# A change to a kernel

A Trainium2 kernel in raw Bass. Each change is traced through the code before it is run; then its result is given, and at the end why.

## The inputs

From the reference program:

~~~python
kernel_name = 'mk_vit_tower_postln_d1_tok_img768_r4_d5e3ba'
~~~

The reference program's inputs, by name, type and shape:

~~~text
x: float32 [64, 3, 96, 96]
L0_tok_W: float32 [192, 768]
L0_tok_b: float32 [192]
L0_attn_w_qkv: float32 [192, 576]
L0_attn_w_proj: float32 [192, 192]
L0_attn_b_proj: float32 [192]
L0_attn_temperature: float32 [12, 1, 1]
L0_ffn_input_ids: int32 [1, 512]
L0_ffn_gate_w: float32 [192, 8]
L0_ffn_gate_bias: float32 [8]
L0_ffn_w1: float32 [8, 192, 768]
L0_ffn_w2: float32 [8, 768, 192]
L0_ffn_w3: float32 [8, 192, 768]
L0_ffn_w1s: float32 [192, 768]
L0_ffn_w2s: float32 [768, 192]
L0_ffn_w3s: float32 [192, 768]
~~~

## The kernel

This version passes the check below. Parts that the changes do not touch are left out, as marked.

~~~python
from contextlib import ExitStack
import numpy as np
import concourse.bass as bass
from concourse import mybir
ALU = mybir.AluOpType
ACT = mybir.ActivationFunctionType
AX = mybir.AxisListType
F32 = mybir.dt.float32
F16 = mybir.dt.float16
I32 = mybir.dt.int32
IMAGES, CHAN, SIDE, PATCH = 64, 3, 96, 16
GRID = SIDE // PATCH
# ... lines 13 to 28 left out
E, I = 8, 768
# ... lines 30 to 53 left out
ROUTE_G = 20
ROUTE_GS = 9
def _columns(fields):
    at, out = 0, {}
    for name, width in fields:
        out[name] = (at, at + width)
        at += width
    return out, at
PAR, PAR_W = _columns([
    ("wtok", KI * C), ("wq", 2 * 2 * RT), ("wk", 2 * 2 * RT), ("wv", 2 * C), ("wproj", 2 * C),
    ("btok", 2), ("bproj", 2), ("wgate", 2 * E), ("temp", TRIPLES), ("gbias", E)])
CON, CON_W = _columns([
    ("ident", 128), ("before", XT), ("eye", N), ("qmask", HH), ("omask", HH), ("rank8", E),
    ("steps", SHT), ("tileno", RTILES), ("upto", E * E), ("below", E * E)])
def build_program(nc, xT, params, consts, w_all, out, xbuf, dbuf, ybuf, rbuf):
    ctx = ExitStack()
    def sb(name, shape, dt=F32):
        return ctx.enter_context(nc.sbuf_tensor(name, shape, dt))
    def sem(name):
        return ctx.enter_context(nc.semaphore(name))
    with ctx:
        W16 = sb("W16", [128, (E + 1) * WF], F16)
        stage = sb("stage", [128, STW])
# ... lines 77 to 90 stand in the diff
        rtop = sb("rtop", [TM, 2, GTILES])
        rout = sb("rout", [TM, GTILES, 3, E])
        ones16 = sb("ones16", [128, XT], F16)
        before16 = sb("before16", [128, XT], F16)
        both = sb("both", [128, SHT * E], F16)
        pos = sb("pos", [XT, 2, SHT], I32)
        wgt = sb("wgt", [XT, 2, SHT])
        fstats = sb("fstats", [128, SHT, 6])
        fmv = sb("fmv", [128, SHT, 2])
        fve = sb("fve", [128, SHT])
        frs = sb("frs", [128, SHT])
        A_SIZES = [("xin", (128, KI, GT)), ("hT", (HC, 2, G, 64)), ("qblk", (RT, 2, G, ROWS)), ("kT", (RT, 2, GT)),
                   ("h0b", (HC, 2, GT)), ("vv", (128, 4, C)), ("S0", (ROWS, 16, 64)), ("S1", (ROWS, 16, 64)),
                   ("PT0", (128, 2, TRIPLES * ROWS)), ("PT1", (128, 2, TRIPLES * ROWS)), ("oT", (RT, 2, GT)),
                   ("tmask", (ROWS, 2, 2, N)), ("h1T", (HC, GTILES, 2, TM)), ("smax", (ROWS, 2, 16)),
                   ("ssum", (ROWS, 2, 16)), ("h1g", (TM, GTILES, C)), ("stats", (TM, GTILES, 6)),
                   ("mv", (TM, GTILES, 2)), ("veps", (TM, GTILES)), ("rstd", (TM, GTILES)), ("ntemp", (ROWS, TRIPLES))]
        arena_w = sum(int(np.prod(s[1:])) for _, s in A_SIZES)
        B_FROM = sum(int(np.prod(dict(A_SIZES)[n][1:])) for n in ("xin", "hT", "qblk", "kT", "h0b"))
        arena = sb("arena", [128, max(arena_w, B_FROM + 2 * SHT * C)])
        def view(v, shape):
            if len(shape) == 1:
                return v
# ... lines 114 to 126 left out
        S, PT = [A["S0"], A["S1"]], [A["PT0"], A["PT1"]]
        smax, ssum, h1g, stats, mv, veps, rstd, ntemp = (A[n] for n in ("smax", "ssum", "h1g", "stats", "mv", "veps",
                                                                        "rstd", "ntemp"))
        def over(name, offset, shape, dt=F32):
            n = int(np.prod(shape)) * (2 if dt == F16 else 4) // 4
            v = arena[:, a_at[name] + offset:a_at[name] + offset + n]
            return view(v.bitcast(F16) if dt == F16 else v, shape)
        xt = over("xin", 0, (2, 2 * C1))
        xT16 = over("xin", 4 * C1, (2, 2, 2, XT), F16)
        sg = over("hT", 0, (I,))
        up = over("qblk", 0, (I,))
        hh = over("qblk", I, (I,))
        yy = over("kT", 0, (2, C))
        hhT = over("kT", 2 * C, (2, IC, XT), F16)
        h1 = over("vv", 0, (SHT, C))
        acc = over("vv", SHT * C, (SHT, C))
        assert a_at["vv"] == B_FROM and 2 * C + IC * XT <= a_at["vv"] - a_at["kT"]
        FS = STW // (2 * C)
        fin = view(stage[:, 0:FS * 2 * C], (FS, 2, C))
        SE = SHT * E
        def routing(at, *shape):
            return view(par[:, at:at + int(np.prod(shape))], shape)
        R3 = routing(0, SHT, 3, E)
        own_at = 3 * SE
# ... lines 151 to 156 stand in the diff
        def K(name):
            a, b = CON[name]
            return con[:, a:b]
        wtok = P("wtok").rearrange("p (c n) -> p c n", c=KI)
        wq = P("wq").rearrange("p (c t n) -> p c t n", c=2, t=2)
        wk = P("wk").rearrange("p (c t n) -> p c t n", c=2, t=2)
        wv = P("wv").rearrange("p (c n) -> p c n", c=2)
        wproj = P("wproj").rearrange("p (t n) -> p t n", t=2)
        wgate = P("wgate").rearrange("p (c n) -> p c n", c=2)
        ident = K("ident")
        s_par = sem("params_in")
        s_xin = sem("group_in")
        s_zero = sem("zeroed")
        s_zfill = sem("dispatch_zeroed")
        s_tok = sem("tok_done")
        s_hT = sem("hT_ready")
        s_h0b = sem("h0b_ready")
        s_qk = sem("qk_done")
        s_q = sem("q_ready")
        s_k = sem("k_ready")
        s_vd = sem("v_done")
        s_v = sem("v_ready")
# ... lines 179 to 194 left out
        s_hTd = sem("h1T_done")
# ... lines 196 to 204 left out
        s_wm = sem("weights_row_squares")
        s_wM = sem("weights_squares")
        s_wst = sem("weights_scale_steps")
        s_ws = sem("weights_scale")
# ... lines 209 to 235 left out
        s_yd = sem("y_done")
# ... lines 237 to 247 left out
        def wait_apart(eng, signal, count):
            count = count if isinstance(count, int) else eng.compute_val(count)
            eng.wait_ge(s_par, 32)
            eng.wait_ge(signal, count)
# ... lines 252 to 267 left out
        COUNT_AT = 3
        WEIGHTS_AT = COUNT_AT + 2
# ... lines 270 to 273 left out
        def _(sp):
            def load_group(g):
                sp.dma_start(xin, xT[:, :, bass.ds(g * GT, GT)].rearrange("c p n -> p c n")).then_inc(s_xin, 16)
            def load_main(e):
                sp.dma_start(stage[:, MAIN:STW], w_all[bass.ds(e, 1), :, MAIN:STW]
                             .rearrange("o p n -> p (o n)")).then_inc(s_win[0], 16)
            def load_tail(e):
                sp.dma_start(stage[:, TAIL:MAIN], w_all[bass.ds(e, 1), :, TAIL:MAIN]
                             .rearrange("o p n -> p (o n)")).then_inc(s_win[1], 16)
            def zero_rows(tile, tiles):
                sp.dma_start(dbuf[bass.ds(tile * XT, tiles * XT), :].rearrange("(t p) n -> p t n", p=128),
                             zero.rearrange("p (o n) -> p o n", o=1).to_broadcast([128, tiles, C])
                             ).then_inc(s_zfill, 16)
            def store_group(g):
                sp.wait_ge(s_h1, g * GTILES + GTILES)
                sp.dma_start(xbuf[bass.ds(g * GT, GT), :].rearrange("(t p) n -> p t n", p=TM),
                             h1g).then_inc(s_h1o, 16)
            def store_choice(g):
                sp.wait_ge(s_rc, g + 1)
                sp.dma_start(rbuf[bass.ds(g * GT, GT), :].rearrange("(t p) n -> p t n", p=TM),
# ... lines 294 to 321 left out
            def load_x(buf, row, b):
                sp.dma_start(xt[:, b, 0:C], buf[bass.ds(row, XT), :]).then_inc(s_xl[b], 16)
                sp.dma_start(xt[:, b, C:2 * C1], buf[bass.ds(row, XT), C1:C]).then_inc(s_xl[b], 16)
# ... lines 325 to 358 left out
            def store_y(i, b):
                sp.wait_ge(s_y, i + 1)
                sp.dma_start(ybuf[bass.ds((i - SH1) * XT, XT), :], yy[:, b, :]).then_inc(s_yo[b], 16)
# ... lines 362 to 374 left out
        def _(pe):
            def embed(g, mt):
# ... lines 377 to 381 left out
                def chunk(c):
                    if c == 0:
                        wait()
                    m = pe.matmul(bank[mt][0:HC, 0:GT], wtok[:, c, mt * HC:(mt + 1) * HC], xin[:, c, :],
# ... lines 386 to 389 left out
            def project(g, x):
                if x == 0:
                    pe.wait_ge(s_hT, g * 2 + 2)
                elif not first(g):
                    pe.wait_ge(s_sm, g * 2)
                w, b0 = ((wq, 0), (wk, 6))[x]
                for tp in range(2):
                    for c in range(2):
                        m = pe.matmul(bank[b0 + tp][0:RT, 0:GT], w[0:HC, c, tp, :], hT[:, c, :, 0:N],
                                      start=(c == 0), stop=(c == 1))
                    m.then_inc(s_qk, 1)
            def values(g):
                pe.wait_ge(s_q, g * 2 + 2)
                for half in range(2):
                    for pair in range(2):
                        at = half * 4 + pair * 2
                        for c in range(2):
                            st = hT[:, c, at:at + 2, :].rearrange("p r m -> p (r m)")
                            m = pe.matmul(bank[half][:, pair * C:(pair + 1) * C], st, wv[0:HC, c, :],
                                          start=(c == 0), stop=(c == 1))
                    m.then_inc(s_vd, 1)
            def scores(g, h, between=None):
                if h == 0:
                    pe.wait_ge(s_q, g * 2 + 2)
                    pe.wait_ge(s_k, g * 2 + 2)
                n = 0
                for tp in range(2):
                    for b in range(4):
                        for j in range(2):
                            im, at = h * 4 + b, (tp * 4 + b) * N
                            m = pe.matmul(bank[4 + 2 * h + j][0:ROWS, at:at + N],
                                          qblk[64 * j:64 * j + 48, tp, im, :],
                                          kT[64 * j:64 * j + 48, tp, im * N:(im + 1) * N], start=True, stop=True)
# ... lines 423 to 428 stand in the diff
                wait_apart(pe, s_pn, g * 2 + h + 1)
                for pair in range(2):
                    for j in range(2):
                        for tp in range(2):
                            at = ((j * 2 + tp) * 2 + pair) * 2
                            src = S[h][:, at:at + 2, :].rearrange("p r m -> p (r m)")
                            m = pe.transpose(bank[2 + pair][:, (tp * 2 + j) * ROWS:(tp * 2 + j + 1) * ROWS],
                                             src, ident[0:ROWS, 0:ROWS])
                    m.then_inc(s_T, 1)
            def heads(g, h):
                pe.wait_ge(s_v, g * 2 + 2)
                if h == 1:
                    pe.wait_ge(s_oT, g * 4 + 2)
                else:
                    pe.wait_ge(s_sm, g * 2 + 1)
                wait_apart(pe, s_PT, g * 4 + 2 * h + 2)
                for r in range(2):
                    for tp in range(2):
                        for pair in range(2):
                            for j in range(2):
                                t = 2 * tp + j
                                at = (tp * 2 + pair) * ROWS
                                wide = 64 if j == 0 else 48
                                m = pe.matmul(bank[4 + r][64 * j:64 * j + wide, at:at + ROWS],
# ... lines 453 to 456 left out
            def proj(g):
                pe.wait_ge(s_oT, g * 4 + 4)
                pe.wait_ge(s_h0b, g + 1)
                for t in range(GTILES):
                    o = bank[6 + t // 2][0:TM, (t % 2) * C:(t % 2 + 1) * C]
                    for tp in range(2):
                        pe.matmul(o, oT[:, tp, t * TM:(t + 1) * TM], wproj[0:RT, tp, :],
                                  start=(tp == 0), stop=False, skip_group_check=True)
                    for c in range(2):
                        m = pe.matmul(o[:, c * HC:(c + 1) * HC], h0b[:, c, t * TM:(t + 1) * TM],
                                      ident[0:HC, 0:HC], start=False, stop=(c == 1), skip_group_check=True)
                    m.then_inc(s_pj, 1)
            def router_T(g, b0=2):
                pe.wait_ge(s_h1, g * GTILES + GTILES)
                for t in range(GTILES):
                    for c in range(2):
                        at = ((t % 2) * 2 + c) * TM
                        m = pe.transpose(bank[b0 + t // 2][0:HC, at:at + TM],
                                         h1g[:, t, c * HC:(c + 1) * HC], ident[0:TM, 0:TM])
                    if t > 0:
                        m.then_inc(s_hTd, 1)
            def router(g, b0=2):
                pe.wait_ge(s_h1T, g * 2 + 2)
                for t in range(GTILES):
                    for c in range(2):
# ... lines 482 to 487 stand in the diff
                o = bank[7][:, 2 * XT:2 * XT + SE + E]
                pe.matmul(o[:, 0:SE], before16[:, :], both[:, :], start=True, stop=False, skip_group_check=True)
                pe.matmul(o[:, SE:], ones16[:, :], both[:, SE - E:], start=False, stop=False, skip_group_check=True)
                for d in range(1, SHT + 1):
                    n = (SHT - d) * E if d > 1 else SE - E
                    if d > 1:
                        n += E
                    m = pe.matmul(o[:, d * E:d * E + n], ones16[:, :], both[:, 0:n], start=False, stop=(d == SHT),
                                  skip_group_check=True)
                m.then_inc(s_cnt, 1)
            def X(i, b):
                pe.wait_ge(s_xl[b], (i - b) * 16 + 32)
                if not first(i):
                    pe.wait_ge(s_xT, i)
                if isinstance(i, int) and i == COUNT_AT + 2:
                    pe.wait_ge(s_cntr, 1)
                for c in range(2):
                    m = pe.transpose(bank[7][:, c * XT:(c + 1) * XT], xt[:, b, c * C1:(c + 1) * C1], ident)
                m.then_inc(s_xd, 1)
            def U(i, b, off):
                pe.wait_ge(s_xT, i + 1)
                for n in range(2):
                    for k in range(2):
                        if not first(i):
                            pe.wait_ge(s_sg if k == 0 else s_up, i * 2 + n - 1)
                        col = k * I + n * (I // 2)
                        parts = ((0, 0, MAIN), (0, 0, MAIN_LO), (1, 0, MAIN), (0, 1, TAIL), (1, 1, TAIL))
                        for z, (lo, tail, at) in enumerate(parts):
                            m = pe.matmul(bank[2 * k + n][:, 0:I // 2], xT16[:, b, lo, tail, :],
                                          W16[:, bass.ds(off + at + col, I // 2)],
                                          start=(z == 0), stop=(z == len(parts) - 1))
                        m.then_inc(s_ud, 1)
            def H(i):
                for q in range(2):
                    pe.wait_ge(s_h, i * 2 + q + 1)
                    for c in range(3):
# ... lines 524 to 533 stand in the diff
                                      start=(ic == 0 and z == 0), stop=(ic == IC - 1 and z == 2))
                m.then_inc(s_yd, 1)
            def shared(i):
# ... lines 537 to 543 stand in the diff
                    X(i + 1, 1 - b)
# ... lines 545 to 551 stand in the diff
                put = embed(0, mt)
                for c in range(KI):
                    put(c)
            project(0, 0)
            project(0, 1)
            values(0)
            def group(g, start=False, last=False):
                scores(g, 0, None if last else embed(g + 1, 0))
                if not start:
                    router_T(g - 1)
                scores(g, 1, None if last else embed(g + 1, 1))
                if not start:
                    router(g - 1)
                    pe.wait_ge(s_lgr, g)
                probsT(g, 0)
                if not last:
                    project(g + 1, 0)
                heads(g, 0)
                probsT(g, 1)
                if not last:
                    project(g + 1, 1)
                heads(g, 1)
                if not last:
                    values(g + 1)
                    pe.wait_ge(s_k, g * 2 + 4)
                else:
                    X(0, 0)
                    pe.wait_ge(s_xT, 1)
                proj(g)
            group(0, start=True)
            with pe.Fori(1, GROUPS - 1) as g:
                group(g)
            group(GROUPS - 1, last=True)
            U(0, 0, 0)
            router_T(GROUPS - 1, 4)
            X(1, 1)
# ... lines 588 to 594 stand in the diff
            step(SH1, 0, shared, expert_of)
            tiles_from(pe, SH1 + 1, SH2, lambda i, b: step(i, b, expert_of, expert_of))
            step(SH2, SH2 % 2, expert_of, shared)
            tiles_from(pe, SH2 + 1, ALLT - 1, lambda i, b: step(i, b, shared, shared))
            step(ALLT - 1, (ALLT - 1) % 2, shared, shared, more=False)
            H(ALLT - 1)
            D(ALLT - 1, 0)
        @block.scalar
        def _(act):
            AC = nc.scalar
            def hT_out(g):
                if not first(g):
                    act.wait_ge(s_h0b, g)
                for mt in range(2):
                    act.wait_ge(s_tok, g * 2 + mt + 1)
                    AC.activation(hT[:, mt, :, 0:N], bank[mt][0:HC, 0:GT].rearrange("p (b n) -> p b n", b=G),
                                  ACT.Identity, bias=P("btok")[0:HC, mt:mt + 1]).then_inc(s_hT, 1)
            def k_out(g):
                for tp in range(2):
                    act.wait_ge(s_qk, g * 4 + 3 + tp)
                    AC.copy(kT[:, tp, :], bank[6 + tp][0:RT, 0:GT]).then_inc(s_k, 1)
            def v_out(g):
                for half in range(2):
                    act.wait_ge(s_vd, g * 2 + half + 1)
                    AC.copy(vv[:, half * 2:half * 2 + 2, :],
                            bank[half][:, 0:2 * C].rearrange("p (a n) -> p a n", a=2)).then_inc(s_v, 1)
# ... lines 621 to 623 left out
            def probsT_out(g, h):
                for pair in range(2):
                    act.wait_ge(s_T, g * 4 + h * 2 + pair + 1)
                    AC.copy(PT[h][:, pair, :], bank[2 + pair][:, 0:TRIPLES * ROWS]).then_inc(s_PT, 1)
            def h1T_out(g, b0=2):
                act.wait_ge(s_hTd, g * 2 + 1)
                AC.copy(h1T[:, 0:2, :, :], bank[b0][0:HC, 0:4 * TM]
                        .rearrange("p (t c n) -> p t c n", t=2, c=2)).then_inc(s_h1T, 1)
                act.wait_ge(s_hTd, g * 2 + 2)
                AC.copy(h1T[:, 2, :, :], bank[b0 + 1][0:HC, 0:2 * TM]
                        .rearrange("p (c n) -> p c n", c=2)).then_inc(s_h1T, 1)
            def logits_out(g, b0=2):
# ... lines 636 to 638 left out
                src = bank[b0 + 1][0:TM, 400:400 + GTILES * E]
# ... lines 640 to 643 left out
            def softplus_ln(g):
                act.wait_ge(s_ra, g * 3 + 2)
                AC.activation(rl[:, 3, :], rl[:, 2, :], ACT.Ln, bias=ones[0:TM, 0:1]).then_inc(s_ra, 1)
            def weights_hi(e, parts=(0, 1)):
                wait_apart(act, s_ws, e + 1)
                for part in parts:
                    a, b = ((MAIN, STW), (TAIL, MAIN))[part]
                    AC.activation(W16[:, bass.ds(e * WF + a, b - a)], stage[:, a:b], ACT.Copy,
                                  scale=wscale[:, 0:1]).then_inc(s_whi, 1)
            def weights_squares(e):
                for i, (a, b) in enumerate(((MAIN, STW), (TAIL, MAIN))):
                    wait_apart(act, s_win[i], e * 16 + 16)
                    AC.activation(W16[:, bass.ds(e * WF + a, b - a)], stage[:, a:b], ACT.Square,
                                  accum_out=wsq[:, i:i + 1]).then_inc(s_wm, 1)
# ... lines 658 to 676 left out
            def scale(i, c):
                if isinstance(i, int) and (i < SH1 or i >= SH2):
                    return shc[:, c:c + 1]
                return sct[:, c, bass.ds(i - SH1, 1)]
            def x_hi(i, b):
                act.wait_ge(s_xd, i + 1)
                AC.activation(xT16[:, b, 0, :, :], bank[7][:, 0:2 * XT].rearrange("p (c n) -> p c n", c=2),
                              ACT.Copy, scale=XS).then_inc(s_xh, 1)
            def silu(i, col):
                for n in range(2):
# ... lines 687 to 689 left out
                    AC.activation(sg[:, n * (I // 2):(n + 1) * (I // 2)], bank[n][:, 0:I // 2], ACT.Silu,
                                  scale=col).then_inc(s_sg, 1)
            def h_hi(i, col):
                for q in range(2):
                    wait_apart(act, s_hd, i * 2 + q + 1)
                    AC.activation(hhT[:, 0, q * 3:q * 3 + 3, :], bank[4 + q][:, 0:3 * XT]
                                  .rearrange("p (c n) -> p c n", c=3), ACT.Copy, scale=col).then_inc(s_hhi, 1)
            def y_out(i, b, reused=True):
                if reused:
                    act.wait_ge(s_yo[b], (i - (SH1 + b)) * 8)
                wait_apart(act, s_yd, i + 1)
                AC.activation(yy[:, b, :], bank[6][:, 0:C], ACT.Copy, scale=scale(i, Y_S)).then_inc(s_y, 1)
            def step(i, b, prev, cur, more=True):
                h_hi(i - 1, scale(i - 1, H_S) if prev else shc[:, H_S:H_S + 1])
                if more:
                    x_hi(i + 1, 1 - b)
                silu(i, scale(i, SILU_S) if cur else shc[:, SILU_S:SILU_S + 1])
# ... lines 707 to 727 left out
            for i in range(2, WEIGHTS_AT):
                if i == COUNT_AT:
# ... lines 730 to 745 left out
            step(ALLT - 1, (ALLT - 1) % 2, False, False, more=False)
            h_hi(ALLT - 1, shc[:, H_S:H_S + 1])
        @block.vector
        def _(dve):
            V = nc.vector
            def q_out(g):
                for tp in range(2):
                    dve.wait_ge(s_qk, g * 4 + 1 + tp)
                    src = bank[tp][0:RT, 0:GT].rearrange("p (b o n) -> p b o n", b=G, o=1).to_broadcast([RT, G, HH, N])
# ... lines 755 to 757 left out
            def mask_max(g, h):
                dve.wait_ge(s_S, g * 2 + h + 1)
                s = S[h][:, :, 0:N]
                for j in range(2):
                    m = V.tensor_tensor(S[h][:, j * 8:j * 8 + 8, 0:N].rearrange("p (t b) m -> p t b m", t=2),
                                        bank[4 + 2 * h + j][0:ROWS, 0:8 * N].rearrange("p (t b m) -> p t b m", t=2, b=4),
# ... lines 764 to 771 left out
            def sums(g, h):
                dve.wait_ge(s_ex, g * 2 + h + 1)
                V.tensor_reduce(ssum[:, h, :], S[h][:, :, 0:N], AX.X, ALU.add).then_inc(s_su, 1)
                dve.wait_ge(s_su, g * 2 + h + 1)
                V.reciprocal(ssum[:, h, :], ssum[:, h, :]).then_inc(s_sr, 1)
            def heads_out(g, h, between=lambda: None):
                for r in range(2):
                    dve.wait_ge(s_O, g * 4 + h * 2 + r + 1)
                for k in range(HH):
                    for r in range(2):
                        src = bank[4 + r][0:RT, 0:4 * ROWS].rearrange("p (t a x) -> p t a x", t=2, a=2)[:, :, :, k * N:(k + 1) * N]
# ... lines 783 to 787 left out
                        else:
                            dve.wait_ge(s_ext, g * 8 + h * 4 + (k - 1) * 2 + r + 1)
                            V.scalar_tensor_tensor(out=dst, in0=src, scalar=msk, in1=dst, op0=ALU.mult,
                                                   op1=ALU.add).then_inc(s_ext if k < HH - 1 else s_oT, 1)
                        between()
            def norm(g, between):
                for t in range(GTILES):
                    dve.wait_ge(s_pj, g * GTILES + min(2 * (t // 2) + 2, GTILES))
                    V.bn_stats(stats[:, t, :], bank[6 + t // 2][0:TM, (t % 2) * C:(t % 2 + 1) * C]).then_inc(s_st, 1)
# ... lines 797 to 802 left out
                V.tensor_scalar(veps, mv[:, :, 1], EPS, None, ALU.add).then_inc(s_var, 1)
# ... lines 804 to 808 left out
                for t in range(GTILES):
                    V.tensor_scalar(h1g[:, t, :], bank[6 + t // 2][0:TM, (t % 2) * C:(t % 2 + 1) * C],
                                    mv[:, t, 0:1], rstd[:, t:t + 1], ALU.subtract, ALU.mult).then_inc(s_h1, 1)
            def choice(g):
# ... lines 813 to 815 left out
                def step(ins):
                    n[0] += 1
                    ins.then_inc(s_rg, 1)
# ... lines 819 to 824 left out
                step(V.tensor_scalar(d, e, 1.0, -1.0, ALU.add, ALU.add))
# ... lines 826 to 830 left out
                step(V.tensor_tensor(d, d, z, ALU.add))
# ... lines 832 to 844 left out
                step(V.tensor_tensor(d, d, z, ALU.add))
                yield
                before()
                step(V.scalar_tensor_tensor(out=sp, in0=rl[:, 0, :], scalar=0.0, in1=d, op0=ALU.max, op1=ALU.add))
# ... lines 849 to 851 left out
                step(V.tensor_tensor(cube(7), rout[:, :, 2, :], over_t(P("gbias")[0:TM]), ALU.add))
                for c in range(2):
                    yield
                    before()
                    step(V.tensor_reduce(rtop[:, 0, :], cube(7), AX.X, ALU.max))
                    yield
                    before()
                    step(V.tensor_tensor(cube(8), cube(7), over_e(rtop[:, 0, :]), ALU.is_equal))
                    yield
                    before()
                    step(V.tensor_tensor(cube(8), cube(8), over_t(K("rank8")[0:TM]), ALU.mult))
                    yield
                    before()
                    step(V.tensor_reduce(rtop[:, 1, :], cube(8), AX.X, ALU.max))
                    yield
                    before()
                    m = V.tensor_tensor(rout[:, :, c, :], cube(8), over_e(rtop[:, 1, :]), ALU.is_equal)
                    if c == 0:
                        step(m)
                        yield
                        before()
                        step(V.scalar_tensor_tensor(out=cube(7), in0=rout[:, :, 0, :], scalar=-BIG, in1=cube(7),
                                                    op0=ALU.mult, op1=ALU.add))
# ... lines 875 to 894 stand in the diff
                V.scalar_tensor_tensor(out=W16[:, bass.ds(e * WF + STW, UPW + DNW)], in0=stage[:, MAIN:STW],
                                       scalar=wscale[:, 0:1], in1=W16[:, bass.ds(e * WF + MAIN, UPW + DNW)],
                                       op0=ALU.mult, op1=ALU.subtract).then_inc(s_wlo, 1)
            def weights_lo_tail(e):
                dve.wait_ge(s_whi, e * 2 + 2)
                tail = W16[C2:128, bass.ds(e * WF + TAIL, UPW)]
                V.scalar_tensor_tensor(out=tail, in0=stage[C2:128, TAIL:MAIN], scalar=wscale[C2:128, 0:1], in1=tail,
                                       op0=ALU.mult, op1=ALU.subtract).then_inc(s_wlo, 1)
            def scale_columns(cols, r, q, done):
                V.tensor_scalar(cols(SILU_S), r, 1.0 / (XS * WS), None, ALU.mult)
                V.tensor_scalar(cols(CLIP_HI), q, LIMIT * XS * WS, None, ALU.mult)
                V.tensor_scalar(cols(CLIP_LO), q, -LIMIT * XS * WS, None, ALU.mult)
                V.tensor_scalar(cols(H_S), r, HS / (XS * WS), None, ALU.mult)
                V.tensor_scalar(cols(Y_S), r, 1.0 / (HS * WS), None, ALU.mult).then_inc(done, 1)
            def group(g, start=False, last=False):
                steps = iter(()) if start else choice(g - 1)
                def between(count=1):
# ... lines 912 to 918 stand in the diff
                weights_lo_main(g)
                between(2)
                heads_out(g, 0)
                between()
                if not last:
                    q_out(g + 1)
                between(2)
                weights_lo_tail(g)
                between(4)
                heads_out(g, 1)
                if last:
                    x_lo(0, 0)
                norm(g, between)
                between(ROUTE_G)
            def scale(i, c):
                return sct[:, c, bass.ds(i - SH1, 1)]
            def x_lo(i, b):
                dve.wait_ge(s_xh, i + 1)
                V.scalar_tensor_tensor(out=xT16[:, b, 1, :, :], in0=bank[7][:, 0:2 * XT].rearrange("p (c n) -> p c n", c=2),
                                       scalar=XS, in1=xT16[:, b, 0, :, :], op0=ALU.mult, op1=ALU.subtract).then_inc(s_xT, 1)
            def h_lo(i, col):
                for q in range(2):
                    dve.wait_ge(s_hhi, i * 2 + q + 1)
                    V.scalar_tensor_tensor(out=hhT[:, 1, q * 3:q * 3 + 3, :], in0=bank[4 + q][:, 0:3 * XT]
# ... lines 943 to 945 left out
            def up_h(i, hi, lo):
                for n in range(2):
                    part = slice(n * (I // 2), (n + 1) * (I // 2))
                    dve.wait_ge(s_ud, i * 4 + 2 * n + 2)
                    V.tensor_scalar(up[:, part], bank[2 + n][:, 0:I // 2], hi, lo, ALU.min, ALU.max).then_inc(s_up, 1)
# ... lines 951 to 954 left out
                    V.scalar_tensor_tensor(out=hh[:, part], in0=sg[:, part], scalar=SILU_LIMIT, in1=up[:, part],
                                           op0=ALU.min, op1=ALU.mult).then_inc(s_h, 1)
            def y_add(i, t):
                dve.wait_ge(s_yd, i + 1)
                V.scalar_tensor_tensor(out=acc[:, bass.ds(t, 1), :].rearrange("p o n -> p (o n)"), in0=bank[6][:, 0:C],
                                       scalar=shc[:, Y_S:Y_S + 1],
                                       in1=h1[:, bass.ds(t, 1), :].rearrange("p o n -> p (o n)"),
                                       op0=ALU.mult, op1=ALU.add).then_inc(s_y, 1)
            def step(i, b, prev, cur, more=True, aside=None):
                h_lo(i - 1, scale(i - 1, H_S) if prev else shc[:, H_S:H_S + 1])
                if more:
                    x_lo(i + 1, 1 - b)
                if aside:
                    aside()
                if cur:
                    up_h(i, scale(i, CLIP_HI), scale(i, CLIP_LO))
                else:
                    up_h(i, shc[:, CLIP_HI:CLIP_HI + 1], shc[:, CLIP_LO:CLIP_LO + 1])
            dve.wait_ge(s_par, 32)
            V.tensor_copy(before16[:, :], K("before"))
            V.tensor_scalar(ntemp, P("temp")[0:ROWS], -1.0, None, ALU.mult).then_inc(s_ntemp, 1)
            dve.wait_ge(s_ntemp, 1)
            for tp in range(2):
                for j in range(2):
                    t = 2 * tp + j
                    V.tensor_scalar(tmask[:, j, tp, :], K("eye")[0:ROWS], ntemp[:, t:t + 1], 1.0,
                                    ALU.mult, ALU.add).then_inc(s_ntemp, 1)
# ... lines 982 to 985 left out
            scale_columns(lambda c: shc[:, c:c + 1], wstat[:, 2:3], wstat[:, 3:4], s_shc)
# ... lines 987 to 1002 left out
            def both_choices():
                dve.wait_ge(s_rin, 16)
                V.tensor_tensor(both[:, :].rearrange("p (k e) -> p k e", k=SHT), chosen[0], chosen[1],
                                ALU.add).then_inc(s_both, 1)
            def positions():
                dve.wait_ge(s_cnt, 1)
                rows = routing(3 * SE, SHT + 1, E)
                V.tensor_copy(rows.rearrange("p k e -> p (k e)"), bank[7][:, 2 * XT:2 * XT + SE + E]).then_inc(s_cntr, 1)
# ... lines 1011 to 1015 left out
                link(V.tensor_reduce(nt, ge, AX.X, ALU.add))
                link(V.tensor_tensor(sq, nt.rearrange("p (o f) -> p o f", o=1).to_broadcast([XT, E, E]),
                                     K("below").rearrange("p (e f) -> p e f", e=E), ALU.mult))
                link(V.tensor_reduce(base, sq, AX.X, ALU.add))
                link(V.tensor_tensor(rows[:, 0:SHT, :], rows[:, 0:SHT, :], over_k(base), ALU.add))
                for c in range(2):
                    link(V.tensor_tensor(cube(2 + c), chosen[c], rows[:, 0:SHT, :], ALU.mult), wait=(c == 1))
                for c in range(2):
                    link(V.tensor_reduce(posf[c], cube(2 + c), AX.X, ALU.add), wait=(c == 1))
# ... lines 1025 to 1027 left out
            def tile_tables():
# ... lines 1029 to 1031 left out
                link(V.tensor_reduce(ends, sq, AX.X, ALU.add))
# ... lines 1033 to 1037 left out
                link(V.tensor_reduce(idx, own, AX.X, ALU.add))
                link(V.tensor_scalar(idx, idx, float(E - 1), None, ALU.min))
                link(V.tensor_scalar(r[0:1], idx[0:1], float(WF), float(WF), ALU.mult, ALU.add))
                link(V.tensor_copy(tile_w[:, :], r[0:1]))
                link(V.tensor_scalar(idx, idx, -1.0, float(E), ALU.mult, ALU.add))
# ... lines 1043 to 1045 left out
                link(V.tensor_reduce(r, hot, AX.X, ALU.add))
                link(V.reciprocal(q, r))
                scale_columns(lambda c: sct[:, c, :], r, q, s_pos)
            def weights_of_choices():
                for c in range(2):
                    link(V.tensor_tensor(cube(4), chosen[c], score, ALU.mult))
                    link(V.tensor_reduce(wgt[:, c, :], cube(4), AX.X, ALU.add))
                link(V.tensor_tensor(posf[0], wgt[:, 0, :], wgt[:, 1, :], ALU.add))
                link(V.tensor_scalar(posf[0], posf[0], 1e-6, None, ALU.max))
                link(V.reciprocal(posf[0], posf[0]))
                for c in range(2):
                    link(V.tensor_tensor(wgt[:, c, :], wgt[:, c, :], posf[0], ALU.mult))
            CLIPS = shc[:, CLIP_HI:CLIP_HI + 1], shc[:, CLIP_LO:CLIP_LO + 1]
            up_h(0, *CLIPS)
            x_lo(1, 1)
            steps = choice(GROUPS - 1)
            def choose(count):
                for _ in range(count):
                    next(steps, None)
            step(1, 1, False, False, aside=lambda: choose(ROUTE_GS))
            dve.wait_ge(s_h1in[0], 16)
            y_add(0, 0)
            step(2, 0, False, False, aside=lambda: choose(ROUTE_G))
            y_add(1, 1)
            for i in range(3, STRAIGHT):
                if i == 6:
                    for q in (1, 2):
                        dve.wait_ge(s_h1in[q], 16)
                step(i, i % 2, False, False)
# ... lines 1075 to 1084 stand in the diff
                elif i == COUNT_AT + 4:
                    tile_tables()
                elif i == COUNT_AT + 5:
                    weights_of_choices()
            def shared(i, b):
                step(i, b, False, False)
                y_add(i - 1, i - 1)
            tiles_from(dve, STRAIGHT, SH1, shared)
            dve.wait_ge(s_pos, 2)
            step(SH1, 0, False, True)
            y_add(SH1 - 1, SH1 - 1)
            tiles_from(dve, SH1 + 1, SH2, lambda i, b: step(i, b, True, True))
            def combine(pair):
                ks = (2 * pair, 2 * pair + 1)
                rows = [acc[:, k, :] for k in ks]
                for k in ks:
                    dve.wait_ge(s_f[k % FS], 32 * (k // FS + 1))
                dve.wait_ge(s_y, ks[1] + 1 if ks[1] < SH1 else ks[1] + 1 + RTILES)
                for c in range(2):
                    for k, row in zip(ks, rows):
                        if c == 1:
                            dve.wait_ge(s_fa, 2 * ks[0] + k % 2 + 1)
                        V.scalar_tensor_tensor(out=row, in0=fin[:, k % FS, c, :], scalar=wgt[:, c, k:k + 1], in1=row,
                                               op0=ALU.mult, op1=ALU.add).then_inc(s_fa, 1)
# ... lines 1109 to 1114 left out
                for q, (lo, hi) in enumerate(BATCHES):
                    if ks[1] == hi - 1:
                        dve.wait_ge(s_fag, hi)
                        V.tensor_scalar(fve[:, lo:hi], fmv[:, lo:hi, 1], EPS, None, ALU.add).then_inc(s_fv, 1)
# ... lines 1119 to 1132 left out
            for i in range(SH2, ALLT):
                step(i, i % 2, i == SH2, False, more=(i < ALLT - 1))
# ... lines 1135 to 1147 left out
        def _(pool):
            PO = nc.gpsimd
            for v, x in ((hT[:, :, :, N:64], 0.0), (S[0][:, :, N:64], 0.0), (S[1][:, :, N:64], 0.0),
                         (zero, 0.0), (ones[:, :], 1.0), (ones16[:, :], 1.0), (phalf[:, :], 0.5), (mhalf[:, :], -0.5)):
                m = PO.memset(v, x)
            m.then_inc(s_zero, 1)
            pool.wait_ge(s_zero, 1)
            pool.wait_ge(s_par, 32)
            def h0b_out(g):
                before = None if first(g) else pool.compute_val(g * GTILES)
                wait_apart(pool, s_hT, g * 2 + 2)
                if before is not None:
                    pool.wait_ge(s_pj, before)
                for mt in range(2):
                    for half in range(2):
                        m = PO.tensor_scalar(
                            h0b[:, mt, half * 4 * N:(half + 1) * 4 * N].rearrange("p (r a n) -> p r a n", r=2, a=2),
                            hT[:, mt, half * 4:half * 4 + 4, 0:N].rearrange("p (a r) n -> p r a n", a=2),
                            P("bproj")[0:HC, mt:mt + 1], None, ALU.add)
                m.then_inc(s_h0b, 1)
            def normalise(g, h):
                pool.wait_ge(s_sr, g * 2 + h + 1)
# ... lines 1170 to 1178 stand in the diff
                    wait_apart(pool, s_rco, g * 16)
                PO.tensor_tensor(rout[:, :, 2, :], rl[:, 6, :].rearrange("p (t e) -> p t e", t=GTILES),
                                 phalf[:, :].rearrange("p (t e) -> p t e", t=GTILES), ALU.pow).then_inc(s_rs, 1)
            def group(g, start=False, last=False):
                normalise(g, 0)
                normalise(g, 1)
                if not start:
                    scores_sqrt(g - 1)
# ... lines 1187 to 1196 stand in the diff
                group(g)
            group(GROUPS - 1, last=True)
            scores_sqrt(GROUPS - 1)
            pool.wait_ge(s_rc, GROUPS)
            PO.dma_start(rbuf[(GROUPS - 1) * GT:TOKENS, :].rearrange("(t p) n -> p t n", p=TM),
                         rout[:, :, :, :].rearrange("p t w e -> p t (w e)")).then_inc(s_rlast, 16)
            pool.wait_ge(s_rlast, 16)
            pool.wait_ge(s_rco, 16 * (GROUPS - 1))
# ... lines 1205 to 1211 stand in the diff
            pool.wait_ge(s_pos, 1)
            for k in range(SHT):
                for c in range(2):
                    PO.indirect_dma_start(dbuf[:, :], bass.IndirectOffsetOnAxis(ap=pos[:, c, k:k + 1], axis=0),
                                          h1[:, k, :], None).then_inc(s_scat, 16)
            def final_rstd(q):
                lo, hi = BATCHES[q]
                pool.wait_ge(s_fv, q + 1)
                PO.tensor_tensor(frs[:, lo:hi], fve[:, lo:hi], mhalf[:, 0:hi - lo], ALU.pow).then_inc(s_fr, 1)
            pool.wait_ge(s_wlo, 2 * (E + 1))
            for b in range(2):
                pool.wait_ge(s_yo[b], 16 * ((RTILES + 1 - b) // 2))
            for k in range(SHT):
                if k >= FS:
                    pool.wait_ge(s_fa, 4 * ((k - FS) // 2) + 4)
                for c in range(2):
                    PO.indirect_dma_start(fin[:, k % FS, c, :], None, ybuf[:, :],
                                          bass.IndirectOffsetOnAxis(ap=pos[:, c, k:k + 1], axis=0)
                                          ).then_inc(s_f[k % FS], 16)
                if k == SHT - 3:
                    final_rstd(0)
            for q in range(1, len(BATCHES)):
# ... lines 1234 to 1248 left out
def kernel(x, L0_tok_W, L0_tok_b, L0_attn_w_qkv, L0_attn_w_proj, L0_attn_b_proj, L0_attn_temperature,
# ... lines 1250 to 1273 left out
    consts = _pack(CON, CON_W, 128, {
        "ident": np.eye(128, dtype=np.float32),
        "before": np.triu(np.ones((XT, XT), np.float32), 1),
# ... lines 1277 to 1282 left out
        "upto": np.broadcast_to(np.tril(np.ones((E, E), np.float32)).reshape(-1), (128, E * E)),
# ... lines 1284 to 1306 left out
~~~

## The check

Each version is built for the chip and then run in the instruction-level simulator with its race detector on. The run must end, and the outputs must be finite and agree with the reference within bounds. A version can fail by a data race, a semaphore race, a deadlock, NaN or inf, wrong values, a read of memory that it has not written, or a refusal by the build. The simulator fills memory that was never written with NaN and refuses most reads of bytes that still belong to an earlier tile.

## Change 1, to the kernel above

~~~diff
--- before.py
+++ after.py
@@ -77,14 +77,13 @@
         par = sb("par", [128, PAR_W])
         con = sb("con", [128, CON_W])
         wsq = sb("wsq", [128, 2])
-        wsum = sb("wsum", [128, 2])
         wstat = sb("wstat", [128, 4])
         wscale = sb("wscale", [128, 1])
         rscale = sb("rscale", [128, E + 1])
         shc = sb("shc", [128, NSC])
         tile_w = sb("tile_w", [1, RTILES], I32)
         sct = sb("sct", [128, NSC, RTILES])
-        ones = sb("ones", [128, 1])
+        ones = sb("ones", [128, 128])
         mhalf = sb("mhalf", [128, 3 * E])
         phalf = sb("phalf", [TM, GTILES * E])
         rl = sb("rl", [TM, 12, GTILES * E])
@@ -151,6 +150,8 @@
         small_at = 9 * SE
         assert small_at + 3 * RTILES + 2 * SHT + 5 * E <= PAR["btok"][0] and RTILES * E <= 3 * SE
         bank = [ctx.enter_context(nc.psum_tensor(f"bank{i}", [128, 512], F32)) for i in range(8)]
+        wtotal = bank[5][:, 500:501]
+        wtotal_last = bank[6][:, 256:257]
         def P(name):
             a, b = PAR[name]
             return par[:, a:b]
@@ -423,6 +424,8 @@
                             n += 1
                             if n == 16:
                                 m.then_inc(s_S, 1)
+                            if h == 0 and n == 14:
+                                weights_sum(g, wtotal)
                             if between and n in EMBED_AFTER:
                                 between(EMBED_AFTER.index(n))
             def probsT(g, h):
@@ -482,6 +485,12 @@
                         m = pe.matmul(bank[b0 + 1][0:TM, 400 + t * E:400 + (t + 1) * E], h1T[:, t, c, :],
                                       wgate[0:HC, c, :], start=(c == 0), stop=(c == 1))
                 m.then_inc(s_lg, 1)
+            def weights_sum(e, o):
+                pe.wait_ge(s_wm, e * 2 + 2)
+                for part in range(2):
+                    m = pe.matmul(o, ones[:, :], wsq[:, part:part + 1], start=(part == 0), stop=(part == 1),
+                                  skip_group_check=True)
+                m.then_inc(s_wM, 1)
             def counts(i):
                 pe.wait_ge(s_both, 1)
                 pe.wait_ge(s_xT, i + 2)
@@ -524,10 +533,12 @@
                         ic = q * 3 + c
                         m = pe.transpose(bank[4 + q][:, c * XT:(c + 1) * XT], hh[:, ic * 128:(ic + 1) * 128], ident)
                     m.then_inc(s_hd, 1)
-            def D(i, off):
+            def D(i, off, summing=False):
                 pe.wait_ge(s_hlo, i * 2 + 2)
                 if not first(i):
                     pe.wait_ge(s_y, i)
+                if summing:
+                    weights_sum(E, wtotal_last)
                 for ic in range(IC):
                     for z, (lo, at) in enumerate(((0, DOWN), (0, DOWN_LO), (1, DOWN))):
                         m = pe.matmul(bank[6][:, 0:C], hhT[:, lo, ic, :], W16[:, bass.ds(off + at + ic * C, C)],
@@ -537,7 +548,7 @@
                 return 0
             def expert_of(i):
                 return pe.value_load(tile_w[0:1, bass.ds(i - SH1, 1)], min_val=0, max_val=E * WF)
-            def step(i, b, prev, cur, more=True, counting=False):
+            def step(i, b, prev, cur, more=True, counting=False, summing=False):
                 prev, cur = prev(i - 1), cur(i)
                 H(i - 1)
                 if more:
@@ -545,7 +556,7 @@
                 U(i, b, cur)
                 if counting:
                     counts(i)
-                D(i - 1, prev)
+                D(i - 1, prev, summing)
             pe.wait_ge(s_par, 32)
             pe.wait_ge(s_zero, 1)
             for mt in range(2):
@@ -588,7 +599,7 @@
             router(GROUPS - 1, 4)
             pe.wait_ge(s_lgr, GROUPS)
             for i in range(1, COUNT_AT + 2):
-                step(i, i % 2, shared, shared, counting=(i == COUNT_AT))
+                step(i, i % 2, shared, shared, counting=(i == COUNT_AT), summing=(i == COUNT_AT + 1))
             tiles_from(pe, COUNT_AT + 2, SH1, lambda i, b: step(i, b, shared, shared))
             pe.wait_ge(s_pos, 2)
             pe.wait_ge(s_wlo, 2 * (E + 1))
@@ -875,20 +886,18 @@
                     else:
                         m.then_inc(s_rc, 1)
                 assert n[0] == ROUTE_G
-            def weights_scale(e):
+            def weights_scale(e, total):
                 dve.wait_ge(s_wM, e + 1)
-                V.tensor_tensor(wstat[:, 0:1], wsum[:, 0:1], wsum[:, 1:2], ALU.add).then_inc(s_wst, 1)
-                dve.wait_ge(s_wst, e * 5 + 1)
-                V.tensor_scalar(wstat[:, 0:1], wstat[:, 0:1], 2.0 ** -120, None, ALU.max).then_inc(s_wst, 1)
-                dve.wait_ge(s_wst, e * 5 + 2)
+                V.tensor_scalar(wstat[:, 0:1], total, 2.0 ** -120, None, ALU.max).then_inc(s_wst, 1)
+                dve.wait_ge(s_wst, e * 4 + 1)
                 V.tensor_scalar(wstat[:, 1:2].bitcast(I32), wstat[:, 0:1].bitcast(I32), 1, 0x3F800000,
                                 ALU.logical_shift_right, ALU.bitwise_and).then_inc(s_wst, 1)
-                dve.wait_ge(s_wst, e * 5 + 3)
+                dve.wait_ge(s_wst, e * 4 + 2)
                 V.tensor_scalar(wstat[:, 2:3], wstat[:, 1:2], 2.0 ** 64, None, ALU.mult).then_inc(s_wst, 1)
-                dve.wait_ge(s_wst, e * 5 + 4)
+                dve.wait_ge(s_wst, e * 4 + 3)
                 V.tensor_copy(rscale[:, bass.ds(e, 1)], wstat[:, 2:3])
                 V.reciprocal(wstat[:, 3:4], wstat[:, 2:3]).then_inc(s_wst, 1)
-                dve.wait_ge(s_wst, e * 5 + 5)
+                dve.wait_ge(s_wst, e * 4 + 4)
                 V.tensor_scalar(wscale[:, 0:1], wstat[:, 3:4], WS, None, ALU.mult).then_inc(s_ws, 1)
             def weights_lo_main(e):
                 dve.wait_ge(s_whi, e * 2 + 1)
@@ -912,7 +921,7 @@
                     for _ in range(count):
                         next(steps, None)
                 mask_max(g, 0)
-                weights_scale(g)
+                weights_scale(g, wtotal)
                 sums(g, 0)
                 mask_max(g, 1)
                 sums(g, 1)
@@ -1075,10 +1084,11 @@
                 if i == COUNT_AT:
                     both_choices()
                     positions()
+                if i == COUNT_AT + 1:
+                    dve.wait_ge(s_yd, i)
+                    weights_scale(E, wtotal_last)
                 y_add(i - 1, i - 1)
-                if i == COUNT_AT + 1:
-                    weights_scale(E)
-                elif i == COUNT_AT + 2:
+                if i == COUNT_AT + 2:
                     weights_lo_main(E)
                 elif i == COUNT_AT + 3:
                     weights_lo_tail(E)
@@ -1170,9 +1180,6 @@
                 s = S[h][:, :, 0:N]
                 PO.tensor_tensor(s, s, ssum[:, h, :].rearrange("p (s o) -> p s o", o=1).to_broadcast([ROWS, 16, N]),
                                  ALU.mult).then_inc(s_pn, 1)
-            def weights_sum(e):
-                wait_apart(pool, s_wm, e * 2 + 2)
-                PO.partition_all_reduce(wsum[:, :], wsq[:, :], 128, bass.bass_isa.ReduceOp.add).then_inc(s_wM, 1)
             def scores_sqrt(g):
                 pool.wait_ge(s_rg, g * ROUTE_G + ROUTE_GS)
                 if not first(g):
@@ -1187,10 +1194,8 @@
                 pool.wait_ge(s_var, g + 1)
                 PO.tensor_tensor(rstd, veps, mhalf[0:TM, 0:GTILES], ALU.pow).then_inc(s_rstd, 1)
                 if not last:
-                    weights_sum(g + 1)
                     h0b_out(g + 1)
             h0b_out(0)
-            weights_sum(0)
             group(0, start=True)
             group(1)
             with pool.Fori(2, GROUPS - 1) as g:
@@ -1205,7 +1210,6 @@
             pool.wait_ge(s_pj, GROUPS * GTILES)
             PO.dma_start(R3.rearrange("p k w e -> p k (w e)"),
                          rbuf.rearrange("(k p) n -> p k n", p=XT)).then_inc(s_rin, 16)
-            weights_sum(E)
             for q in range(3):
                 pool.wait_ge(s_h1in[q], 16)
             pool.wait_ge(s_zfill, 16 * (GROUPS - 1))
~~~

### Trace

1. The hunks in order.
 - Allocation: `wsum` goes, `ones` grows from [128, 1] to [128, 128].
 - Names: `wtotal` is `bank[5][:, 500:501]`, `wtotal_last` is `bank[6][:, 256:257]`.
 - PE `scores`: `weights_sum(g, wtotal)` at h == 0, n == 14.
 - PE `weights_sum`: waits on `s_wm`, two matmuls, increments `s_wM`.
 - PE `D`, `step`, and the straight loop: `summing` at i == 4.
 - DVE `weights_scale`: total read from PSUM, `s_wst` counts 5 become 4.
 - DVE `group` passes `wtotal`; the straight loop runs `weights_scale(E, wtotal_last)` before `y_add`.
 - Pool: `weights_sum` and its three calls go.

2. Space. Shapes: HH = 3, ROWS = 108, RT = 112, GT = 288, SHT = 18, as the printed slices suggest. With tail 1536, up 1536 and down 1152 columns, STW is 4224 and WF 6912. `W16` takes 124416 bytes and `stage` 16896. The arena is max(12146, 5632 + 6912 = 12544) words, 50176 bytes. `par` is about 11392 and `con` about 1984. `sct`, `rl`, `rout`, the two 16-bit masks, `both` and the other small tensors give about 4600 bytes, and `ones` gives 512. The sum is near 209980 against about 208 KiB. The new amount is 504 bytes net, so about 2800 bytes remain.

3. Operands. `pe.matmul(o, ones[:, :], wsq[:, part:part + 1], ...)` has K = 128, M = 128, N = 1, all float32, SBUF inputs and PSUM output. Row p of the output is the sum over all k of `wsq[k, part]`, so every partition gets the total of both columns after the second matmul. That replaces the all-reduce plus `tensor_tensor` add. The DVE `tensor_scalar` has one PSUM input and an SBUF output, which is legal. Rounding in the sum hardly matters: the next op keeps only exponent bits.

4. Who writes `ones`? Pool's `(ones[:, :], 1.0)` memset covers the new width. `s_zero` is incremented on the last memset, and each Q7 core takes its own 16 partitions in instruction order, so completion of the last on all cores covers this one. PE runs `pe.wait_ge(s_zero, 1)` before its first work. ACT's `ones[0:TM, 0:1]` still names a column of ones.

5. Does the sum's start flag damage the scores in bank 5? Scores at h = 0 write banks 4 and 5, columns 0 to 288, each matmul with `start=True, stop=True`. Clearing bits leaves data, and nothing there accumulates. n = 14 is tp = 1, b = 2, j = 1, in bank 5; n = 15 goes to bank 4, n = 16 to bank 5 and clears bits again, but only after the pair of sum matmuls. The pair is consecutive, so its second member adds to its first. The embedding chain open in bank 0 is untouched.

6. Row tiles. The j = 1 scores use rows 64 to 111 and the sum uses all rows, in the same bank. Could they run at once? The full-array matmul needs the rows the score holds, so it is no disjoint row tile. PE matmuls start and complete in program order, and each needs the shared rows.

7. DVE against PE in bank 5. `mask_max(g, 0)` waits on `s_S`, incremented at n = 16, after the sum. PE then does `scores(g, 1)` in banks 6 and 7, the embedding in banks 0 and 1, router work and `probsT` in 2 and 3, and `project(g + 1, 0)` in 0 and 1. The next bank 5 writer is `heads(g, 0)`, columns up to 432. It waits for `s_PT` at g*4 + 2, which follows `s_T`, `s_pn`, `s_sr`. `s_sr` comes from `sums(g, 0)`, issued after `weights_scale(g, wtotal)`, whose waits on `s_wst` prove the PSUM read complete. Closed for g = 0, 4 and 7 alike.

8. Earlier readers of bank 5 when the sum is written: `heads_out(g - 1, 1)`. `proj(g - 1)` waited for `s_oT` at g*4, ahead of `scores(g, 0)` on PE. Closed.

9. Counts. `s_wM`: groups 0 to 7 give 8, the straight loop gives the ninth; DVE waits for e + 1, with E = 8 needing 9. `s_wst`: increments are on max, shift, multiply and reciprocal, four per e; waits are e*4 + 1 to 4. For e = 0: 1, 2, 3, 4; e = 5: 21 to 24; e = 8: 33 to 36. Each wait follows its producer. One engine increments each semaphore.

10. Reuse of `wsq`. ACT's squares for e + 1 write it again. `weights_hi(e)` waits for `s_ws` at e + 1, which follows `s_wM` and hence the PE read. The printed lines do not show the ACT call order, but hi(e) must precede the `stage` reload for e + 1, so the next squares come after it if the SP load waits on hi or lo; those lines are left out.

11. Does the new PE wait deadlock? PE now holds `s_S` for h = 0 until `s_wm` reaches g*2 + 2. A cycle would need ACT to place `weights_squares(g)` behind its exponentials of (g, 0), which need `mask_max(g, 0)`. ACT's group order is in left-out lines. What is printed: pool used to run `weights_sum(g + 1)` at the end of group g, ahead of `h0b_out(g + 1)`, which fits squares done within group g. That is a hint, not proof. The load side is free: `weights_lo_tail(g)` precedes `heads_out(g, 1)` on DVE, which PE needs for `proj(g)`, so stage is released before `scores(g + 1, 0)`. This stays the open risk.

12. The last sum. At i = 4, PE runs H(3), X(5), U(4), then D(3). D waits for `s_hlo` at 8 and `s_y` at 3, so `y_add(2)` has finished with bank 6. The sum writes column 256, then D writes columns 0 to 191 and raises `s_yd` to 4. DVE runs step 4, waits for `s_yd` >= 4, and reads column 256 with PE quiet in bank 6. D(4) waits for `s_y` >= 4, raised by `y_add(3)` after `weights_scale`. No collision. ACT's step 4 needs H(3), X(5) and U(4), all issued before the new wait, so squares(E) even after ACT's step 4 would still be reachable.

13. Does moving `weights_scale(E)` before `y_add(3)` starve anyone? It needs `s_wM` = 9, issued before D(3)'s `s_yd`, so it is already met. `weights_lo_main(E)` still follows at i = 5.

14. Removed pool waits. `h0b_out(g + 1)` keeps its own `s_hT` and `s_pj` waits. The `R3` load keeps `s_pj` at GROUPS*GTILES. The scatters keep `s_h1in`, `s_zfill` and `s_pos`. No printed access relied on pool's `s_wm` wait, and `wsum` has no printed reader left.

15. Weighing. No fault is met in the printed lines. The riskiest new access is the DVE read of `wtotal` beside PE traffic in bank 5, closed by the `s_wst`, `s_sr`, `s_pn`, `s_PT` chain before `heads(g, 0)`. What remains is the unseen ACT order behind the new PE wait, which could only give a deadlock. The forecast is that the version passes.

Verdict before the run: it passes the check (chance of passing: 84 in 100).

### Result

The version passed the check. It also gave the right result on a Trainium2 chip.

## Why change 1 passed

A near version failed with a data race:

~~~text
PsumBankConflict: PSUM bank conflict (core 0): DVE READ(bank3) and the earlier PE WRITE(bank3) both use PSUM bank 3, partitions 0-31, and nothing orders them: the earlier instruction is PE instruction #180 and engine DVE is only synchronized with PE instructions through #174.
Prior Instruction I-617 :  PE Matmult out=[dt.float32@bank3_set+96:[[512, 96], [1, 96]]] in=[dt.float32@con_set:[[495, 96], [1, 96]], dt.float32@arena_set+12016:[[12544, 96], [1, 96]]] start_tensor_calc=True stop_tensor_calc=True is_transpose=True tile_size=(128, 128) tile_position=(0, 0)  update:S[h1T_done]++1
[cut]
~~~

From that version to this one (the hunks that bear on the fault; 3 others are left out):

~~~diff
--- before.py
+++ after.py
@@ -151,5 +151,5 @@
         assert small_at + 3 * RTILES + 2 * SHT + 5 * E <= PAR["btok"][0] and RTILES * E <= 3 * SE
         bank = [ctx.enter_context(nc.psum_tensor(f"bank{i}", [128, 512], F32)) for i in range(8)]
-        wtotal = bank[3][:, 432:433]
+        wtotal = bank[5][:, 500:501]
         wtotal_last = bank[6][:, 256:257]
         def P(name):
@@ -425,4 +425,6 @@
                             if n == 16:
                                 m.then_inc(s_S, 1)
+                            if h == 0 and n == 14:
+                                weights_sum(g, wtotal)
                             if between and n in EMBED_AFTER:
                                 between(EMBED_AFTER.index(n))
@@ -567,5 +569,4 @@
             def group(g, start=False, last=False):
                 scores(g, 0, None if last else embed(g + 1, 0))
-                weights_sum(g, wtotal)
                 if not start:
                     router_T(g - 1)
~~~

The risk is DVE's read of `total` in PSUM while PE runs ahead. Inside `weights_scale` DVE waits only for `s_wM` before that read, which says the sum is written. It does not stop PE's next write to that bank.

The near version put `wtotal` in `bank[3]` and called `weights_sum(g, wtotal)` just before `router_T(g - 1)`. That function makes six transposes. The last, t = 2 and c = 1, goes to bank 3 at column 96 and increments `h1T_done`, as the message prints. It is PE #180 and DVE is synchronized through #174, likely the second sum matmul. The message gives the rule: two engines used bank 3, partitions 0-31, with no order. The Trainium skill's PSUM page adds that disjoint columns of one bank and quadrant still collide.

Now the sum lies in `bank[5][:, 500:501]` and is issued at n == 14, before the bank's last score at n = 16 raises `s_S`. DVE passes `mask_max(g, 0)`, which waits for `s_S`, before it reads the total. PE's next bank 5 write is in `heads(g, 0)`. Its `wait_apart(pe, s_PT, g * 4 + 2 * h + 2)` depends on `s_T`, `s_pn` and `s_sr`, and `s_sr` follows the `s_wst` waits in `weights_scale`.

The trace in hindsight. Step 7 decided it: it names the next bank 5 writer and the chain that holds it behind the DVE read. Step 5's n = 14, 15, 16 order and step 9's counts recount correctly.

One phrase in step 3 is false: "the next op keeps only exponent bits". The next op is `ALU.max` with `2.0 ** -120`; the shift and mask come second. Step 2's "504 bytes net" is also wrong: `ones` grows by 508 bytes per partition and `wsum` gives back 8, so the net is 500, which does not alter its conclusion.

Steps 10 and 11 rested on left-out ACT and SP lines, and step 11 called its argument "a hint, not proof". The pass settles that PE's new `s_wm` wait causes no deadlock and that no race on `wsq` was reported. It also settles that the build took the kernel, which step 2's estimate could only suggest. The chip's right result is a separate run.

To carry over. When a small PE result moves into a PSUM bank that other work shares, find the next PE write to that bank after the reader's wait, whatever its columns, and name the semaphore chain that holds it until the read is complete. Check also that the last PE write before the read is covered by a wait of the reader.
